# Pre-norm masked graph attention layer, then pre-norm adjacency convolution layer with residuals

A Trainium2 kernel in raw Bass, and a series of changes to it. Each change is traced through the code, then its result is given.

The kernel streams 64 batches through a software pipeline: in step `i`, attention runs for batch `i`, batch `i + 1` is normalised, and batches `i - 1` and `i - 2` pass through the output projection and the second layer. Each step has four slots, one per pair of heads, numbered `g = i * PAIRS + c`. In the steps the tensor engine forms each fp32 product from high and low F32R halves with three matmuls; the scalar engine writes the high half and the vector engine writes the low half. Dense products rotate over three PSUM banks, while scores, transposed probabilities and attention output have banks of their own. Every engine runs its own instruction stream, and semaphore counts order them.

## The reference

~~~python
import numpy as np
import jax
import jax.numpy as jnp
def _softmax(x, axis=-1):
    return jax.nn.softmax(x, axis=axis)
def _gelu(x):
    return jax.nn.gelu(x, approximate=True)
def _silu(x):
    return jax.nn.silu(x)
def _sigmoid(x):
    return jax.nn.sigmoid(x)
def _layernorm(x, axis=-1, eps=1e-5):
    m = jnp.mean(x, axis=axis, keepdims=True)
    v = jnp.var(x, axis=axis, keepdims=True)
    return (x - m) / jnp.sqrt(v + eps)
def _scatter_add(tgt, idx, src, axis=0):
    return tgt.at[idx].add(src)
def _segment_sum(src, seg, n):
    return jax.ops.segment_sum(src, seg, n)
kernel_name = 'mk_adj_preln_d2_adj_512_b2dbd4'
def setup_inputs(seed: int = 0):
    np.random.seed(seed)
    _w = jnp.asarray
    def _rec_inputs():
        import jax
        import jax.numpy as jnp
        _gk = jax.random.key(seed)
        x = -0.0002928 + 1 * jax.random.normal(jax.random.fold_in(_gk, 1), (64, 256, 512), jnp.float32)
        _w = (1.0 + jnp.arange(256, dtype=jnp.float32)) ** -0.5
        _w = _w / _w.mean()
        _pij = jnp.clip(0.03125 * _w[:, None] * _w[None, :], 0.0, 1.0)
        _a = jax.random.uniform(jax.random.fold_in(_gk, 2), (256, 256)) < _pij
        _af = _a.astype(jnp.float32)
        adj = _af
        return x, adj
    x, adj = _rec_inputs()
    def _L0_gnn_setup():
        import jax, jax.numpy as jnp
        import numpy as np
        B, N, D, H = (4, 2048, 512, 8)
        HD = D // H
        key = jax.random.key(seed)
        ks = jax.random.split(key, 10)
        x = jax.random.normal(ks[0], (B, N, D), dtype=jnp.float32)
        adj = (jax.random.uniform(ks[1], (N, N)) < 0.1).astype(jnp.float32)
        s = 1.0 / np.sqrt(D)
        Wq = jax.random.normal(ks[2], (D, D), dtype=jnp.float32) * s
        Wk = jax.random.normal(ks[3], (D, D), dtype=jnp.float32) * s
        Wv = jax.random.normal(ks[4], (D, D), dtype=jnp.float32) * s
        Wo = jax.random.normal(ks[5], (D, D), dtype=jnp.float32) * s
        bq = jnp.zeros((D,), jnp.float32)
        bk = jnp.zeros((D,), jnp.float32)
        bv = jnp.zeros((D,), jnp.float32)
        bo = jnp.zeros((D,), jnp.float32)
        return {'x': x, 'adj': adj, 'Wq': Wq, 'bq': bq, 'Wk': Wk, 'bk': bk, 'Wv': Wv, 'bv': bv, 'Wo': Wo, 'bo': bo}
    _L0_gnn_all = _L0_gnn_setup()
    _L0_gnn_in = {k: v for k, v in _L0_gnn_all.items() if k in ('Wq', 'bq', 'Wk', 'bk', 'Wv', 'bv', 'Wo', 'bo', )}
    del _L0_gnn_all
    def _L1_gnn_setup():
        import jax, jax.numpy as jnp
        import numpy as np
        B, N, D, O = (8, 4096, 512, 512)
        key = jax.random.key(seed)
        k1, k2, k3, k4 = jax.random.split(key, 4)
        x = jax.random.normal(k1, (B, N, D), dtype=jnp.float32)
        adj = jax.random.uniform(k2, (N, N), dtype=jnp.float32)
        weight = jax.random.normal(k3, (D, O), dtype=jnp.float32) * 0.02
        bias = jax.random.normal(k4, (O,), dtype=jnp.float32) * 0.02
        return {'x': x, 'adj': adj, 'weight': weight, 'bias': bias}
    _L1_gnn_all = _L1_gnn_setup()
    _L1_gnn_in = {k: v for k, v in _L1_gnn_all.items() if k in ('weight', 'bias', )}
    del _L1_gnn_all
    return {
        "x": x,
        "adj": adj,
        "L0_gnn_Wq": _L0_gnn_in["Wq"],
        "L0_gnn_bq": _L0_gnn_in["bq"],
        "L0_gnn_Wk": _L0_gnn_in["Wk"],
        "L0_gnn_bk": _L0_gnn_in["bk"],
        "L0_gnn_Wv": _L0_gnn_in["Wv"],
        "L0_gnn_bv": _L0_gnn_in["bv"],
        "L0_gnn_Wo": _L0_gnn_in["Wo"],
        "L0_gnn_bo": _L0_gnn_in["bo"],
        "L1_gnn_weight": _L1_gnn_in["weight"],
        "L1_gnn_bias": _L1_gnn_in["bias"],
    }
def reference(x, adj, L0_gnn_Wq, L0_gnn_bq, L0_gnn_Wk, L0_gnn_bk, L0_gnn_Wv, L0_gnn_bv, L0_gnn_Wo, L0_gnn_bo, L1_gnn_weight, L1_gnn_bias):
    import jax
    import jax.numpy as jnp
    def _L0_gnn_ref(x, adj, Wq, bq, Wk, bk, Wv, bv, Wo, bo):
        import jax, jax.numpy as jnp
        import numpy as np
        B, N, D, H = (4, 2048, 512, 8)
        HD = D // H
        b, n, d = x.shape
        q = (x @ Wq + bq).reshape(b, n, H, HD)
        k = (x @ Wk + bk).reshape(b, n, H, HD)
        v = (x @ Wv + bv).reshape(b, n, H, HD)
        scores = jnp.einsum('bqhd,bkhd->bhqk', q, k) / jnp.sqrt(jnp.float32(HD))
        scores = scores + (1.0 - adj)[None, None, :, :] * -1000000000.0
        attn = jax.nn.softmax(scores, axis=-1)
        out = jnp.einsum('bhqk,bkhd->bqhd', attn, v).reshape(b, n, d)
        return out @ Wo + bo
    def _L1_gnn_ref(x, adj, weight, bias):
        import jax, jax.numpy as jnp
        import numpy as np
        B, N, D, O = (8, 4096, 512, 512)
        y = jnp.einsum('nm,bmd->bnd', adj, x)
        out = jnp.einsum('bnd,do->bno', y, weight) + bias
        return out
    h = jnp.maximum(_layernorm(x, axis=-1), 0.0)
    x = x + _L0_gnn_ref(h, adj, L0_gnn_Wq, L0_gnn_bq, L0_gnn_Wk, L0_gnn_bk, L0_gnn_Wv, L0_gnn_bv, L0_gnn_Wo, L0_gnn_bo)
    h = jnp.maximum(_layernorm(x, axis=-1), 0.0)
    x = x + _L1_gnn_ref(h, adj, L1_gnn_weight, L1_gnn_bias)
    return x
_drawn_inputs = setup_inputs
def setup_inputs(seed=0):
    import zlib
    import numpy as np
    out = dict(_drawn_inputs(seed))
    spreads = {'L0_gnn_bq': (0.0, 0.8),
     'L0_gnn_bk': (0.0, 0.8),
     'L0_gnn_bv': (0.0, 0.1),
     'L0_gnn_bo': (0.0, 0.1)}
    factors = {'L1_gnn_bias': 7.348}
    for name, (base, spread) in spreads.items():
        noise = np.random.default_rng([zlib.crc32(name.encode()), seed]).standard_normal(out[name].shape)
        drawn = base * np.exp(spread * noise) if base else spread * noise
        out[name] = jnp.asarray(drawn.astype(out[name].dtype))
    for name, factor in factors.items():
        out[name] = (out[name] * factor).astype(out[name].dtype)
    return out
~~~

## The kernel

This version passes the check below.

~~~python
from contextlib import ExitStack
import concourse.bass as bass
from concourse import mybir
F32 = mybir.dt.float32
F32R = mybir.dt.float32r
ALU = mybir.AluOpType
ACT = mybir.ActivationFunctionType
P = 128
EPS = 1e-5
MASK = 1e9
HUGE = 3.0e38
def adjacency_layers(nc, x, adj, Wq, bq, Wk, bk, Wv, bv, Wo, bo, W1, b1, out):
    NB, N, D = x.shape
    H = 8
    HD = D // H
    NT = N // P
    DC = D // P
    PAIRS = H // 2
    RING = 4
    SCALE = 1.0 / HD ** 0.5
    assert HD * 2 == P and PAIRS == DC and N * 2 == D and SCALE == 0.125
    FIRST, END = 2, NB - 2
    assert (END - FIRST) % RING == 0
    FILLS = [
        (0, "qk", 0), (0, "v", 0), (0, "v", 1),
        (1, "qk", 0), (1, "wo", 0), (1, "wo", 1),
        (2, "qk", 0), (2, "ht", 0), (2, "ht", 1), (2, "w1", 0), (2, "w1", 1),
        (3, "qk", 0), (3, "y", 0), (3, "y", 1),
    ]
    LAG = {"v": 0, "wo": 1, "ht": -1, "w1": 2, "y": 1}
    BANKS = 3
    STAGES = 2
    def exists(batch):
        return not isinstance(batch, int) or 0 <= batch < NB
    def pair_exists(g):
        return not isinstance(g, int) or 0 <= g < NB * PAIRS
    def fill_count(i, f):
        slot, kind, part = FILLS[f]
        if kind == "qk":
            g = i * PAIRS + (slot + 1)
            return g + 1 if pair_exists(g) else None
        n = i - LAG[kind]
        return n * 2 + (part + 1) if exists(n) else None
    def fills_of(i, slot):
        return [f for f, fill in enumerate(FILLS) if fill[0] == slot and fill_count(i, f) is not None]
    def bank_user_before(i, f):
        bank, k, t = f % BANKS, f, i
        while True:
            k -= 1
            if k < 0:
                k, t = len(FILLS) - 1, t - 1
                if isinstance(t, int) and t < -1:
                    return None
            if k % BANKS == bank and fill_count(t, k) is not None:
                return FILLS[k][1], fill_count(t, k)
    def times(eng, step):
        for i in range(-1, FIRST):
            step(i, i % RING)
        with eng.Fori(0, (END - FIRST) // RING) as m:
            for j in range(RING):
                step(m * RING + (FIRST + j), (FIRST + j) % RING)
        for i in range(END, NB + 2):
            step(i, i % RING)
    with ExitStack() as ctx:
        def sb(name, shape, dt=F32):
            return ctx.enter_context(nc.sbuf_tensor(name, shape, dt))
        def sem(name):
            return ctx.enter_context(nc.semaphore(name))
        def split_pair(name, shape):
            return sb(name + "_hi", shape, F32R), sb(name + "_lo", shape, F32R)
        wq, wk, wv, wo, w1 = (split_pair(n, [P, DC, D]) for n in ("wq", "wk", "wv", "wo", "w1"))
        adjT = split_pair("adjT", [P, NT, N])
        mask = sb("mask", [P, NT, N])
        cbias = sb("cbias", [P, D])
        obias = sb("obias", [P, D])
        ident = sb("ident", [P, P])
        stage = sb("stage", [P, STAGES, DC, D])
        bias_rows = sb("bias_rows", [3 * DC, P])
        bias_cols = sb("bias_cols", [P, 3 * DC])
        bqs = sb("bqs", [P, DC])
        ones = sb("ones", [1, P])
        nhalf, eps = sb("nhalf", [P, NT]), sb("eps", [P, NT])
        xr = sb("xr", [P, RING, NT, D])
        h = sb("h", [P, NT, D])
        hT = split_pair("hT", [P, DC, N])
        qT = split_pair("qT", [P, 2, N])
        kT = split_pair("kT", [P, 2, N])
        v = split_pair("v", [P, 2, NT, D])
        logit = sb("logit", [P, 2, NT, N])
        adjn = logit[:, 0, :, :]
        bvb = logit[:, 1, :, :].rearrange("p a (b c) -> p (a b) c", c=P)
        low = sb("low", [P, 2 * NT])
        prob = sb("prob", [P, 2, NT, N])
        rows = prob[0:1, :, :, :].rearrange("p a b c -> p a (b c)")
        total = sb("total", [P, 2 * NT])
        rtotal = sb("rtotal", [P, 2 * NT])
        pT = split_pair("pT", [P, 2, NT, N])
        oT = split_pair("oT", [P, DC, N])
        z = sb("z", [P, NT, D])
        h2 = split_pair("h2", [P, NT, D])
        yT = split_pair("yT", [P, DC, N])
        st1 = sb("st1", [P, NT, 6]); mv1 = sb("mv1", [P, NT, 2]); rs1 = sb("rs1", [P, NT]); ve1 = sb("ve1", [P, NT])
        st2 = sb("st2", [P, NT, 6]); mv2 = sb("mv2", [P, NT, 2]); rs2 = sb("rs2", [P, NT]); ve2 = sb("ve2", [P, NT])
        def bank(name):
            return ctx.enter_context(nc.psum_tensor(name, [P, 512], F32))
        dense = [bank(f"dense{b}") for b in range(BANKS)]
        score = [bank(f"score{e}") for e in range(2)]
        probT = [bank(f"probT{e}") for e in range(2)]
        attn = bank("attn")
        x_loaded = [sem(f"x_loaded{r}") for r in range(RING)]
        x_stored = [sem(f"x_stored{r}") for r in range(RING)]
        w_loaded = [sem(f"w_loaded{n}") for n in range(5)]
        adj_loaded, bias_loaded = sem("adj_loaded"), sem("bias_loaded")
        ident_ready, ones_ready, powers_ready = sem("ident_ready"), sem("ones_ready"), sem("powers_ready")
        w_hi, w_lo = sem("w_hi"), sem("w_lo")
        adj_turned, adj_hi, adj_lo = sem("adj_turned"), sem("adj_hi"), sem("adj_lo")
        mask_ready, bias_ready = sem("mask_ready"), sem("bias_ready")
        bias_turned, bias_cols_ready = sem("bias_turned"), sem("bias_cols_ready")
        bias_filled, cbias_ready = sem("bias_filled"), sem("cbias_ready")
        KINDS = ("qk", "v", "wo", "ht", "w1", "y")
        filled = {k: sem(f"{k}_filled") for k in KINDS}
        hi_done = {k: sem(f"{k}_hi_done") for k in ("qk", "v", "ht", "y")}
        drained = {k: sem(f"{k}_drained") for k in KINDS}
        score_filled, logit_ready, exp_done = sem("score_filled"), sem("logit_ready"), sem("exp_done")
        rtotal_ready, prob_ready = sem("rtotal_ready"), sem("prob_ready")
        probT_filled, pT_hi_done, pT_ready = sem("probT_filled"), sem("pT_hi_done"), sem("pT_ready")
        attn_filled, oT_hi_done, oT_ready = sem("attn_filled"), sem("oT_hi_done"), sem("oT_ready")
        stats1, mv1_ready, rs1_ready, h_ready, xc_ready = (sem(n) for n in ("stats1", "mv1_ready", "rs1_ready", "h_ready", "xc_ready"))
        stats2, mv2_ready, rs2_ready, z_ready, xb_ready = (sem(n) for n in ("stats2", "mv2_ready", "rs2_ready", "z_ready", "xb_ready"))
        var1_ready, var2_ready = sem("var1_ready"), sem("var2_ready")
        h2_hi_done, h2_ready = sem("h2_hi_done"), sem("h2_ready")
        def f32(ap):
            return ap.bitcast(F32)
        WEIGHTS = [(wq, Wq, -SCALE), (wk, Wk, 1.0), (wv, Wv, 1.0), (wo, Wo, 1.0), (w1, W1, 1.0)]
        block = ctx.enter_context(nc.Block())
        @block.sync
        def _(sp):
            def load_x(b, r):
                sp.dma_start(xr[:, r, :, :], x[b].rearrange("(t p) d -> p t d", p=P)).then_inc(x_loaded[r], 16)
            def load_w(n):
                sp.dma_start(stage[:, n % STAGES, :, :], WEIGHTS[n][1].rearrange("(c p) n -> p c n", p=P)).then_inc(w_loaded[n], 16)
            load_x(0, 0)
            load_w(0)
            load_w(1)
            sp.dma_start(adjn[:, :, :], adj.rearrange("(t p) m -> p t m", p=P)).then_inc(adj_loaded, 16)
            load_x(1, 1)
            for n in range(STAGES, len(WEIGHTS)):
                sp.wait_ge(w_lo, n - 1)
                if n == 3 + 1:
                    load_x(2, 2)
                    load_x(3, 3)
                load_w(n)
            def step(i, r):
                if exists(i - 2):
                    sp.wait_ge(drained["w1"], (i - 2) * NT + NT)
                    s = (r - 2) % RING
                    sp.dma_start(out[i - 2].rearrange("(t p) d -> p t d", p=P), xr[:, s, :, :]).then_inc(x_stored[s], 16)
                    if exists(i + 2):
                        sp.wait_ge(x_stored[s], (i - 2) * 4 + (16 - 4 * s))
                        load_x(i + 2, s)
            times(sp, step)
            for s in range(RING):
                sp.wait_ge(x_stored[s], 16 * (NB // RING))
        @block.gpsimd
        def _(pool):
            for n, b in enumerate((bq, bk, bv)):
                pool.dma_start(bias_rows[n * DC:(n + 1) * DC, :], b.rearrange("(c p) -> c p", p=P)).then_inc(bias_loaded, 16)
            pool.dma_start(rows[:, 0, :], bo.rearrange("(a n) -> a n", a=1)).then_inc(bias_loaded, 16)
            pool.dma_start(rows[:, 1, :], b1.rearrange("(a n) -> a n", a=1)).then_inc(bias_loaded, 16)
            pool.memset(nhalf[:, :], -0.5).then_inc(powers_ready, 1)
            pool.memset(eps[:, :], EPS).then_inc(powers_ready, 1)
            pool.memset(ident[:, :], 0.0).then_inc(ident_ready, 1)
            pool.memset(ones[:, :], 1.0).then_inc(ones_ready, 1)
            pool.wait_ge(ident_ready, 1)
            pool.affine_select(out=ident[:, :], in_=ident[:, :], compare_op=ALU.not_equal, fill=1.0,
                               base=0, pattern=[[-1, P]], channel_multiplier=1).then_inc(ident_ready, 1)
            pool.wait_ge(powers_ready, 2)
            def norm_scale(mv, mv_ready, ve, var_ready, rs, rs_ready, n):
                pool.wait_ge(mv_ready, (n + 1) * NT)
                pool.tensor_tensor(ve[:, :], mv[:, :, 1], eps[:, :], ALU.add).then_inc(var_ready, 1)
                pool.wait_ge(var_ready, n + 1)
                pool.tensor_tensor(rs[:, :], ve[:, :], nhalf[:, :], ALU.pow).then_inc(rs_ready, 1)
            def step(i, r):
                for c in range(PAIRS):
                    g = i * PAIRS + c
                    if pair_exists(g):
                        for e in range(2):
                            if e == 0:
                                pool.wait_ge(rtotal_ready, g + 1)
                            pool.tensor_tensor(
                                prob[:, e, :, :], prob[:, e, :, :],
                                rtotal[:, e * NT:(e + 1) * NT].unsqueeze(2).to_broadcast((P, NT, N)),
                                ALU.mult).then_inc(prob_ready, 1)
                    if c == 0 and exists(i + 1):
                        norm_scale(mv1, mv1_ready, ve1, var1_ready, rs1, rs1_ready, i + 1)
                    if c == 1 and exists(i + 1):
                        pool.wait_ge(h_ready, (i + 2) * NT)
                        if isinstance(i, int) and i == -1:
                            pool.wait_ge(cbias_ready, 1)
                        s = (r + 1) % RING
                        for t in range(NT):
                            pool.tensor_tensor(xr[:, s, t, :], xr[:, s, t, :], cbias[:, :], ALU.add).then_inc(xc_ready, 1)
                    if c == 1 and exists(i - 1):
                        norm_scale(mv2, mv2_ready, ve2, var2_ready, rs2, rs2_ready, i - 1)
                    if c == 2 and exists(i - 1):
                        pool.wait_ge(z_ready, i * NT)
                        s = (r - 1) % RING
                        for t in range(NT):
                            pool.tensor_tensor(xr[:, s, t, :], xr[:, s, t, :], obias[:, :], ALU.add).then_inc(xb_ready, 1)
            times(pool, step)
        @block.scalar
        def _(act):
            for n, (w, _, scale) in enumerate(WEIGHTS):
                act.wait_ge(w_loaded[n], 16)
                act.activation(w[0][:, :, :], stage[:, n % STAGES, :, :], ACT.Copy, scale=scale).then_inc(w_hi, 1)
                if n == 0:
                    act.wait_ge(adj_turned, 1)
                    act.activation(adjT[0][:, :, :].rearrange("p a b -> p (a b)"), score[0][:, :], ACT.Copy).then_inc(adj_hi, 1)
            act.wait_ge(bias_ready, 1)
            def hi_of_fill(i, r, f):
                slot, kind, part = FILLS[f]
                if kind not in hi_done:
                    return
                acc = dense[f % BANKS]
                count = fill_count(i, f)
                act.wait_ge(filled[kind], count)
                if kind == "qk":
                    c, ring = (slot + 1) % PAIRS, (slot + 1) % 2
                    act.activation(qT[0][:, ring, :], acc[:, 0:N], ACT.Identity, bias=bqs[:, c:c + 1])
                    act.activation(kT[0][:, ring, :], acc[:, N:2 * N], ACT.Identity,
                                   bias=bias_cols[:, DC + c:DC + c + 1]).then_inc(hi_done[kind], 1)
                elif kind == "v":
                    act.activation(v[0][:, r % 2, part, :], acc[:, :], ACT.Copy).then_inc(hi_done[kind], 1)
                elif kind == "ht":
                    act.activation(hT[0][:, 2 * part:2 * part + 2, :].rearrange("p a b -> p (a b)"), acc[:, :],
                                   ACT.Relu).then_inc(hi_done[kind], 1)
                elif kind == "y":
                    act.activation(yT[0][:, 2 * part:2 * part + 2, :].rearrange("p a b -> p (a b)"), acc[:, :],
                                   ACT.Copy).then_inc(hi_done[kind], 1)
            def step(i, r):
                for c in range(PAIRS):
                    g = i * PAIRS + c
                    if pair_exists(g - 1):
                        for e in range(2):
                            act.wait_ge(probT_filled, (g - 1) * 2 + (e + 1))
                            act.activation(pT[0][:, e, :, :].rearrange("p a b -> p (a b)"), probT[e][:, :],
                                           ACT.Copy).then_inc(pT_hi_done, 1)
                    if pair_exists(g):
                        for e in range(2):
                            for t in range(NT):
                                k = e * NT + t
                                act.wait_ge(logit_ready, g * 2 * NT + (k + 1))
                                act.activation(prob[:, e, t, :], logit[:, e, t, :], ACT.Exp, bias=low[:, k:k + 1],
                                               scale=-1.0, accum_out=total[:, k:k + 1]).then_inc(exp_done, 1)
                    for f in fills_of(i, c):
                        hi_of_fill(i, r, f)
                    if c == 2 and exists(i - 1):
                        act.wait_ge(z_ready, i * NT)
                        for t in range(NT):
                            act.activation(h2[0][:, t, :], z[:, t, :], ACT.Relu).then_inc(h2_hi_done, 1)
                    if pair_exists(g - 1):
                        act.wait_ge(attn_filled, g)
                        co = (c - 1) % PAIRS
                        for e in range(2):
                            act.activation(oT[0][e * HD:(e + 1) * HD, co, :], attn[0:HD, e * N:(e + 1) * N],
                                           ACT.Copy).then_inc(oT_hi_done, 1)
            times(act, step)
        @block.vector
        def _(dve):
            def lo(out_lo, acc, hi, inc, op0=ALU.add, scalar=0.0):
                return dve.scalar_tensor_tensor(out=out_lo, in0=acc, scalar=scalar, in1=hi, op0=op0,
                                                op1=ALU.subtract).then_inc(inc, 1)
            dve.wait_ge(bias_turned, 1)
            dve.tensor_copy(bias_cols[:, :], score[1][:, 0:3 * DC]).then_inc(bias_cols_ready, 1)
            dve.wait_ge(bias_cols_ready, 1)
            dve.tensor_scalar(bqs[:, :], bias_cols[:, 0:DC], -SCALE, None, ALU.mult).then_inc(bias_ready, 1)
            dve.tensor_copy(bvb[:, :, :], bias_cols[:, 2 * DC:3 * DC].unsqueeze(2).to_broadcast((P, DC, P))).then_inc(bias_ready, 1)
            for n, (w, _, scale) in enumerate(WEIGHTS):
                dve.wait_ge(w_hi, n + 1)
                dve.scalar_tensor_tensor(out=w[1][:, :, :].rearrange("p a b -> p (a b)"),
                                         in0=stage[:, n % STAGES, :, :].rearrange("p a b -> p (a b)"), scalar=scale,
                                         in1=f32(w[0][:, :, :]).rearrange("p a b -> p (a b)"),
                                         op0=ALU.mult, op1=ALU.subtract).then_inc(w_lo, 1)
                if n == 0:
                    dve.tensor_scalar(mask[:, :, :], adjn[:, :, :], -1.0, 1.0, ALU.mult, ALU.add).then_inc(mask_ready, 1)
                    dve.wait_ge(mask_ready, 1)
                    dve.tensor_scalar(mask[:, :, :], mask[:, :, :], MASK, None, ALU.mult).then_inc(mask_ready, 1)
                    dve.wait_ge(adj_hi, 1)
                    lo(adjT[1][:, :, :].rearrange("p a b -> p (a b)"), score[0][:, :],
                       f32(adjT[0][:, :, :]).rearrange("p a b -> p (a b)"), adj_lo)
                if n == 3:
                    dve.wait_ge(bias_filled, 2)
                    dve.tensor_copy(cbias[:, :], dense[0][:, :]).then_inc(cbias_ready, 1)
                    dve.tensor_copy(obias[:, :], dense[1][:, :]).then_inc(cbias_ready, 1)
            def statistics(src, st, stats, n):
                for t in range(NT):
                    dve.bn_stats(st[:, t, :], src[:, t, :]).then_inc(stats, 1)
                dve.wait_ge(stats, (n + 1) * NT)
            def mean_variance(st, mv, mv_ready):
                for t in range(NT):
                    dve.bn_aggr(mv[:, t, :], st[:, t, :]).then_inc(mv_ready, 1)
            def normalise(dst, src, mv, rs, done):
                for t in range(NT):
                    dve.tensor_scalar(dst[:, t, :], src[:, t, :], mv[:, t, 0:1], rs[:, t:t + 1],
                                      ALU.subtract, ALU.mult).then_inc(done, 1)
            def drain_fill(i, r, f):
                slot, kind, part = FILLS[f]
                acc = dense[f % BANKS]
                count = fill_count(i, f)
                if kind in hi_done:
                    dve.wait_ge(hi_done[kind], count)
                else:
                    dve.wait_ge(filled[kind], count)
                if kind == "qk":
                    c, ring = (slot + 1) % PAIRS, (slot + 1) % 2
                    dve.scalar_tensor_tensor(out=qT[1][:, ring, :], in0=acc[:, 0:N], scalar=bqs[:, c:c + 1],
                                             in1=f32(qT[0][:, ring, :]), op0=ALU.add, op1=ALU.subtract)
                    dve.scalar_tensor_tensor(out=kT[1][:, ring, :], in0=acc[:, N:2 * N], scalar=bias_cols[:, DC + c:DC + c + 1],
                                             in1=f32(kT[0][:, ring, :]), op0=ALU.add, op1=ALU.subtract)\
                       .then_inc(drained[kind], 1)
                elif kind == "v":
                    lo(v[1][:, r % 2, part, :], acc[:, :], f32(v[0][:, r % 2, part, :]), drained[kind])
                elif kind == "ht":
                    lo(hT[1][:, 2 * part:2 * part + 2, :].rearrange("p a b -> p (a b)"), acc[:, :],
                       f32(hT[0][:, 2 * part:2 * part + 2, :]).rearrange("p a b -> p (a b)"), drained[kind], op0=ALU.max)
                elif kind == "y":
                    lo(yT[1][:, 2 * part:2 * part + 2, :].rearrange("p a b -> p (a b)"), acc[:, :],
                       f32(yT[0][:, 2 * part:2 * part + 2, :]).rearrange("p a b -> p (a b)"), drained[kind])
                elif kind == "wo":
                    s = (r - 1) % RING
                    dve.wait_ge(xc_ready, count)
                    dve.tensor_tensor(xr[:, s, part, :], acc[:, :], xr[:, s, part, :], ALU.add).then_inc(drained[kind], 1)
                elif kind == "w1":
                    s = (r - 2) % RING
                    dve.wait_ge(xb_ready, count)
                    dve.tensor_tensor(xr[:, s, part, :], acc[:, :], xr[:, s, part, :], ALU.add).then_inc(drained[kind], 1)
            def step(i, r):
                for c in range(PAIRS):
                    g = i * PAIRS + c
                    if pair_exists(g):
                        dve.wait_ge(mask_ready, 2)
                    if pair_exists(g - 1):
                        for e in range(2):
                            if e == 1 and pair_exists(g):
                                dve.wait_ge(score_filled, g + 1)
                            dve.wait_ge(pT_hi_done, (g - 1) * 2 + (e + 1))
                            lo(pT[1][:, e, :, :].rearrange("p a b -> p (a b)"), probT[e][:, :],
                               f32(pT[0][:, e, :, :]).rearrange("p a b -> p (a b)"), pT_ready)
                    if pair_exists(g):
                        if not pair_exists(g - 1):
                            dve.wait_ge(score_filled, g + 1)
                        for e in range(2):
                            for t in range(NT):
                                k = e * NT + t
                                dve.tensor_tensor_reduce(
                                    out=logit[:, e, t, :], in0=score[e][:, t * N:(t + 1) * N], in1=mask[:, t, :],
                                    scale=1.0, scalar=HUGE, op0=ALU.add, op1=ALU.min,
                                    accum_out=low[:, k:k + 1]).then_inc(logit_ready, 1)
                    fills = fills_of(i, c)
                    for f in fills:
                        if FILLS[f][1] == "qk":
                            drain_fill(i, r, f)
                    if pair_exists(g):
                        dve.wait_ge(exp_done, (g + 1) * 2 * NT)
                        dve.reciprocal(rtotal[:, :], total[:, :]).then_inc(rtotal_ready, 1)
                    if c == 0 and exists(i + 1):
                        n, s = i + 1, (r + 1) % RING
                        dve.wait_ge(x_loaded[s], n * 4 + (16 - 4 * s))
                        statistics(xr[:, s, :, :], st1, stats1, n)
                    if c == 1 and exists(i + 1):
                        s = (r + 1) % RING
                        dve.wait_ge(rs1_ready, i + 2)
                        normalise(h, xr[:, s, :, :], mv1, rs1, h_ready)
                    if c == 2 and exists(i - 1):
                        s = (r - 1) % RING
                        dve.wait_ge(rs2_ready, i)
                        normalise(z, xr[:, s, :, :], mv2, rs2, z_ready)
                    for f in fills:
                        if FILLS[f][1] != "qk":
                            drain_fill(i, r, f)
                    if c == 0 and exists(i + 1):
                        mean_variance(st1, mv1, mv1_ready)
                    if c == 1 and exists(i - 1):
                        s = (r - 1) % RING
                        dve.wait_ge(drained["wo"], i * NT)
                        statistics(xr[:, s, :, :], st2, stats2, i - 1)
                    if c == 2 and exists(i - 1):
                        for t in range(NT):
                            dve.wait_ge(h2_hi_done, (i - 1) * NT + (t + 1))
                            lo(h2[1][:, t, :], z[:, t, :], f32(h2[0][:, t, :]), h2_ready, op0=ALU.max)
                    if pair_exists(g - 1):
                        co = (c - 1) % PAIRS
                        dve.wait_ge(oT_hi_done, g * 2)
                        for e in range(2):
                            lo(oT[1][e * HD:(e + 1) * HD, co, :], attn[0:HD, e * N:(e + 1) * N],
                               f32(oT[0][e * HD:(e + 1) * HD, co, :]), oT_ready)
                    if c == 1 and exists(i - 1):
                        mean_variance(st2, mv2, mv2_ready)
            times(dve, step)
        @block.tensor
        def _(pe):
            def three(acc, a, b, first, last):
                pe.matmul(acc, a[0], b[0], start=first, stop=False)
                pe.matmul(acc, a[0], b[1], start=False, stop=False)
                return pe.matmul(acc, a[1], b[0], start=False, stop=last)
            def half(pair, *index):
                return pair[0][index], pair[1][index]
            ALL = slice(None)
            def cols(k, width=P):
                return slice(k * width, (k + 1) * width)
            pe.wait_ge(adj_loaded, 16)
            pe.wait_ge(ident_ready, 2)
            for t in range(NT):
                for m in range(NT):
                    mm = pe.transpose(score[0][:, m * N + t * P:m * N + (t + 1) * P], adjn[:, t, cols(m)], ident[:, :])
            mm.then_inc(adj_turned, 1)
            pe.wait_ge(bias_loaded, 5 * 16)
            pe.transpose(score[1][:, 0:3 * DC], bias_rows[:, :], ident[0:3 * DC, 0:3 * DC]).then_inc(bias_turned, 1)
            pe.wait_ge(ones_ready, 1)
            pe.matmul(dense[1][:, :], ones[:, :], rows[:, 1, :], start=True, stop=True).then_inc(bias_filled, 1)
            pe.matmul(dense[0][:, :], ones[:, :], rows[:, 0, :], start=True, stop=False)
            pe.wait_ge(bias_ready, 2)
            pe.wait_ge(w_loaded[3], 16)
            for c in range(DC):
                mm = pe.matmul(dense[0][:, :], bvb[:, c, :], stage[:, 3 % STAGES, c, :], start=False, stop=(c == DC - 1))
            mm.then_inc(bias_filled, 1)
            pe.wait_ge(cbias_ready, 2)
            def fill(i, r, f):
                slot, kind, part = FILLS[f]
                acc = dense[f % BANKS]
                before = bank_user_before(i, f)
                if before:
                    pe.wait_ge(drained[before[0]], before[1])
                static = isinstance(i, int)
                if kind == "qk":
                    if static and i == -1:
                        pe.wait_ge(w_lo, 2)
                    if slot == 3:
                        pe.wait_ge(drained["ht"], (i + 2) * 2)
                    c = (slot + 1) % PAIRS
                    for w, at in ((wq, 0), (wk, N)):
                        for k in range(DC):
                            mm = three(acc[:, at:at + N], half(w, ALL, k, cols(c)), half(hT, ALL, k, ALL),
                                       k == 0, k == DC - 1)
                elif kind == "v":
                    if static and i == 0:
                        pe.wait_ge(w_lo, 3)
                    for k in range(DC):
                        mm = three(acc[:, :], half(hT, ALL, k, cols(part)), half(wv, ALL, k, ALL), k == 0, k == DC - 1)
                elif kind == "ht":
                    if part == 0:
                        pe.wait_ge(h_ready, (i + 2) * NT)
                    for k in range(2):
                        for t in range(NT):
                            mm = pe.transpose(acc[:, k * N + t * P:k * N + (t + 1) * P],
                                              h[:, t, cols(2 * part + k)], ident[:, :])
                elif kind == "wo":
                    if part == 0:
                        pe.wait_ge(oT_ready, i * H)
                    if static and i == 1:
                        pe.wait_ge(w_lo, 4)
                    for k in range(DC):
                        mm = three(acc[:, :], half(oT, ALL, k, cols(part)), half(wo, ALL, k, ALL), k == 0, k == DC - 1)
                elif kind == "y":
                    if part == 0:
                        pe.wait_ge(h2_ready, i * NT)
                    if static and i == 1:
                        pe.wait_ge(adj_lo, 1)
                    for k in range(2):
                        for t in range(NT):
                            mm = three(acc[:, k * N:(k + 1) * N], half(h2, ALL, t, cols(2 * part + k)),
                                       half(adjT, ALL, t, ALL), t == 0, t == NT - 1)
                elif kind == "w1":
                    if part == 0:
                        pe.wait_ge(drained["y"], (i - 1) * 2)
                    if static and i == 2:
                        pe.wait_ge(w_lo, 5)
                    for k in range(DC):
                        mm = three(acc[:, :], half(yT, ALL, k, cols(part)), half(w1, ALL, k, ALL), k == 0, k == DC - 1)
                mm.then_inc(filled[kind], 1)
            def step(i, r):
                for c in range(PAIRS):
                    g = i * PAIRS + c
                    if pair_exists(g - 1):
                        for e in range(2):
                            if pair_exists(g - 2):
                                pe.wait_ge(pT_ready, (g - 2) * 2 + (e + 1))
                            pe.wait_ge(prob_ready, (g - 1) * 2 + (e + 1))
                            for t in range(NT):
                                for m in range(NT):
                                    mm = pe.transpose(probT[e][:, m * N + t * P:m * N + (t + 1) * P],
                                                      prob[:, e, t, cols(m)], ident[:, :])
                            mm.then_inc(probT_filled, 1)
                    if pair_exists(g):
                        pe.wait_ge(drained["qk"], g + 1)
                        if pair_exists(g - 1):
                            pe.wait_ge(logit_ready, g * 2 * NT)
                        else:
                            pe.wait_ge(adj_lo, 1)
                        for t in range(NT):
                            for n, (qa, ka) in enumerate(((0, 0), (0, 1), (1, 0))):
                                for e in range(2):
                                    rowsl = slice(e * HD, (e + 1) * HD)
                                    mm = pe.matmul(score[e][:, t * N:(t + 1) * N], qT[qa][rowsl, c % 2, cols(t)],
                                                   kT[ka][rowsl, c % 2, :], start=(n == 0), stop=(n == 2))
                        mm.then_inc(score_filled, 1)
                    for f in fills_of(i, c):
                        fill(i, r, f)
                    if pair_exists(g - 1):
                        if pair_exists(g - 2):
                            pe.wait_ge(oT_ready, (g - 1) * 2)
                        co = (c - 1) % PAIRS
                        ring = (r if c else r - 1) % 2
                        if c == 1:
                            pe.wait_ge(drained["v"], i * NT + NT)
                        for e in range(2):
                            pe.wait_ge(pT_ready, (g - 1) * 2 + (e + 1))
                            for t in range(NT):
                                mm = three(attn[0:HD, e * N:(e + 1) * N], half(v, ALL, ring, t, cols(2 * co + e, HD)),
                                           half(pT, ALL, e, t, ALL), t == 0, t == NT - 1)
                        mm.then_inc(attn_filled, 1)
            times(pe, step)
_INS = ["x", "adj", "L0_gnn_Wq", "L0_gnn_bq", "L0_gnn_Wk", "L0_gnn_bk", "L0_gnn_Wv", "L0_gnn_bv",
        "L0_gnn_Wo", "L0_gnn_bo", "L1_gnn_weight", "L1_gnn_bias"]
def kernel(**inputs):
    import numpy as _np
    import concourse.bacc as _bacc
    from concourse import mybir as _mybir
    from concourse.bass_utils import run_bass_kernel_spmd as _run
    nc = _bacc.Bacc("TRN2", target_bir_lowering=False, num_devices=1)
    arrays, args = {}, []
    for name in _INS:
        a = _np.ascontiguousarray(inputs[name])
        arrays[f"in_{name}_dram"] = a
        args.append(nc.dram_tensor(f"in_{name}_dram", a.shape, _mybir.dt.from_np(a.dtype), kind="ExternalInput").ap())
    shape = tuple(inputs["x"].shape)
    args.append(nc.dram_tensor("out_0_dram", shape, _mybir.dt.float32, kind="ExternalOutput").ap())
    adjacency_layers(nc, *args)
    r = _run(nc, [arrays], core_ids=[0])
    return r.results[0]["out_0_dram"]
~~~

## The check

Each version is built for the chip and then run in the instruction-level simulator with its race detector on. The run must end, and the outputs must be finite and agree with the reference within bounds. A version can fail by a data race (a PSUM bank conflict among them), a semaphore race, a deadlock, NaN or inf, wrong values, a read of memory that it has not written, or a refusal by the build. The simulator fills memory that was never written with NaN and refuses most reads of bytes that still belong to an earlier tile.

## Change 1, to the kernel above

~~~diff
--- before.py
+++ after.py
@@ -390,8 +390,8 @@
                             lo(h2[1][:, t, :], z[:, t, :], f32(h2[0][:, t, :]), h2_ready, op0=ALU.max)
                     if pair_exists(g - 1):
                         co = (c - 1) % PAIRS
-                        dve.wait_ge(oT_hi_done, g * 2)
-                        for e in range(2):
+                        for e in range(2):
+                            dve.wait_ge(oT_hi_done, (g - 1) * 2 + (e + 1))
                             lo(oT[1][e * HD:(e + 1) * HD, co, :], attn[0:HD, e * N:(e + 1) * N],
                                f32(oT[0][e * HD:(e + 1) * HD, co, :]), oT_ready)
                     if c == 1 and exists(i - 1):
~~~

The single wait on `oT_hi_done` before both low halves of `oT` becomes one wait per `e`, each at its own count. Two things are to be checked: whether the count `(g - 1) * 2 + (e + 1)` is reached only after the scalar engine has written that half of `oT[0]`, and whether the vector and scalar engines' accesses to the `attn` bank stay safe relative to each other.

`oT_hi_done` receives two increments per pair, one attached to each `ACT.Copy` that writes `oT[0][e * HD:(e + 1) * HD, co, :]`. Before pair `g - 1` it stands at `(g - 1) * 2`. The value `(g - 1) * 2 + (e + 1)` therefore appears only when half `e` of `oT[0]` has been written, so the count is right for the data.

`attn` is one `[P, 512]` F32 tensor, 2048 bytes per partition, which is a whole bank. Both halves use partitions 0 to 63: columns 0 to 255 for `e = 0`, columns 256 to 511 for `e = 1`. At `g = 1` the vector engine is released at count 1, and its first `lo` reads `attn[0:HD, 0:N]`. The scalar engine's second copy reads the other columns and raises the count to 2 only when it finishes, which that `lo` has not awaited.

The Trainium skill (PSUM — Partial Sum Buffer) bars two engines from one bank and quadrant at once, reads and disjoint columns included. These two reads are unordered in quadrants 0 and 1 of that bank.

Verdict: it fails with a data race.

Result: the version failed with a data race.

~~~text
PsumBankConflict: PSUM bank conflict (core 0): DVE READ(attn) and the earlier Activation READ(attn) both use PSUM bank 7, partitions 0-31, and nothing orders them: the earlier instruction is Activation instruction #28 and engine DVE is only synchronized with Activation instructions through #27. Two engines may not access one 2048-byte PSUM bank within the same 32-partition quadrant at the same time, reads included and whether or not their bytes overlap (here partitions 0-63 on Activation and 0-63 on DVE): the bank is one single-ported RAM per partition and the hardware does not arbitrate. On trn2 the NEFF runs to completion and NRT reports TRAINIUM_NC_ERROR_TYPE_PSUM_COLLISION (NRT_EXEC_COMPLETED_WITH_ERR, code 1004), a colliding read can return corrupted data and a colliding Activation or DVE write is mostly dropped; measured for every pairing of a PE write, an Activation read or write and a DVE read or write in one block, clean across quadrants and across banks. Order the two with a semaphore wait, or put them on different banks. (neuron-cc's scheduler fences such pairs, in a pass concourse does not run; Tile serializes the accesses to each PSUM bank.)
[cut]
~~~

## Change 2, to the kernel above

~~~diff
--- before.py
+++ after.py
@@ -337,18 +337,14 @@
             def step(i, r):
                 for c in range(PAIRS):
                     g = i * PAIRS + c
-                    if pair_exists(g):
-                        dve.wait_ge(mask_ready, 2)
                     if pair_exists(g - 1):
                         for e in range(2):
-                            if e == 1 and pair_exists(g):
-                                dve.wait_ge(score_filled, g + 1)
                             dve.wait_ge(pT_hi_done, (g - 1) * 2 + (e + 1))
                             lo(pT[1][:, e, :, :].rearrange("p a b -> p (a b)"), probT[e][:, :],
                                f32(pT[0][:, e, :, :]).rearrange("p a b -> p (a b)"), pT_ready)
                     if pair_exists(g):
-                        if not pair_exists(g - 1):
-                            dve.wait_ge(score_filled, g + 1)
+                        dve.wait_ge(score_filled, g + 1)
+                        dve.wait_ge(mask_ready, 2)
                         for e in range(2):
                             for t in range(NT):
                                 k = e * NT + t
~~~

The vector engine's waits on `score_filled` and `mask_ready` move after both `lo` calls for `pT[1]`, and `score_filled` is awaited once for every pair. Two things are to be checked: whether `pT_hi_done` alone orders each `lo` write of `pT[1]` after the tensor engine's reads of the previous pair, and whether every `tensor_tensor_reduce` runs after its `score` banks and `mask` are complete.

In slot `g` the tensor engine issues the transposes of pair `g - 1` first and that pair's `attn` matmuls last. The matmuls that read `pT` of pair `g - 2` thus stand in slot `g - 1`, ahead of those transposes, and the Trainium skill (TensorE: Matmul & The Clock Gate) states that matmuls complete in program order. `probT_filled` at `(g - 1) * 2 + (e + 1)` therefore implies those reads are over. The scalar engine awaits it before raising `pT_hi_done`, and each `lo` awaits `pT_hi_done`, so its write of `pT[1]` is ordered.

`score_filled` rises once per pair, on the last of 12 score matmuls, so `g + 1` covers both `score` banks of pair `g`. `mask_ready` gets its second increment from the multiplication by `MASK`, so count 2 means a finished `mask`. Both waits precede every `tensor_tensor_reduce`. The following pair's score matmuls await four `logit_ready` increments more, which keeps the banks still while they are read. Pair `g`'s own matmuls need `drained["qk"]` and `logit_ready` counts raised in slot `g - 1`, so the later wait closes no circle.

Verdict: it passes the check.

Result: the version passed the check.

## Change 3, on top of change 2

~~~diff
--- before.py
+++ after.py
@@ -337,14 +337,18 @@
             def step(i, r):
                 for c in range(PAIRS):
                     g = i * PAIRS + c
+                    if pair_exists(g):
+                        dve.wait_ge(mask_ready, 2)
                     if pair_exists(g - 1):
                         for e in range(2):
+                            if e == 1 and pair_exists(g):
+                                dve.wait_ge(score_filled, g + 1)
                             dve.wait_ge(pT_hi_done, (g - 1) * 2 + (e + 1))
                             lo(pT[1][:, e, :, :].rearrange("p a b -> p (a b)"), probT[e][:, :],
                                f32(pT[0][:, e, :, :]).rearrange("p a b -> p (a b)"), pT_ready)
                     if pair_exists(g):
+                        dve.wait_ge(mask_ready, 2)
                         dve.wait_ge(score_filled, g + 1)
-                        dve.wait_ge(mask_ready, 2)
                         for e in range(2):
                             for t in range(NT):
                                 k = e * NT + t
~~~

The vector engine again waits on `mask_ready` before the `pT[1]` work and on `score_filled` before its second half, while the later waits remain, in swapped order. Two things are to be checked: whether the tensor engine can raise `score_filled` to `g + 1` without the `pT_ready` increment that follows that wait, and whether the repeated waits use counts that are reached and stay reached.

For pair `g` the tensor engine raises `score_filled` after the transposes of pair `g - 1` and 12 score matmuls. The transposes await `pT_ready` at `(g - 2) * 2 + (e + 1)`, which are pair `g - 2`'s increments, made by the vector engine in slot `g - 1`. They also await `prob_ready`, which follows the `rtotal_ready` increment of that same slot. The matmuls await `drained["qk"]` at `g + 1` and `logit_ready` at `g * 2 * NT`, both likewise raised in slot `g - 1`. None of these is the `pT_ready` increment of pair `g - 1`, `e = 1`, that the new wait precedes; the `attn` matmuls needing that one come later in the tensor engine's stream. No circle forms.

`mask_ready` reaches 2 in the vector engine's preamble, before any step. `score_filled` gains one per pair and nothing in the kernel lowers either semaphore. Both `score_filled` waits use `g + 1`, so the second finds its count already met, and the swapped order changes nothing. At `g = 0` no previous pair exists, and the later `score_filled` wait alone orders the reductions after their matmuls. After the last pair `pair_exists(g)` is false, so no wait asks for a count beyond the final one.

Verdict: it passes the check.

Result: the version passed the check.

## Change 4, on top of change 2

~~~diff
--- before.py
+++ after.py
@@ -292,11 +292,11 @@
                     dve.wait_ge(bias_filled, 2)
                     dve.tensor_copy(cbias[:, :], dense[0][:, :]).then_inc(cbias_ready, 1)
                     dve.tensor_copy(obias[:, :], dense[1][:, :]).then_inc(cbias_ready, 1)
-            def statistics(src, st, stats, n):
+            def statistics(src, st, stats, mv, mv_ready, n):
                 for t in range(NT):
                     dve.bn_stats(st[:, t, :], src[:, t, :]).then_inc(stats, 1)
+                dve.wait_ge(mask_ready, 2)
                 dve.wait_ge(stats, (n + 1) * NT)
-            def mean_variance(st, mv, mv_ready):
                 for t in range(NT):
                     dve.bn_aggr(mv[:, t, :], st[:, t, :]).then_inc(mv_ready, 1)
             def normalise(dst, src, mv, rs, done):
@@ -343,8 +343,8 @@
                             lo(pT[1][:, e, :, :].rearrange("p a b -> p (a b)"), probT[e][:, :],
                                f32(pT[0][:, e, :, :]).rearrange("p a b -> p (a b)"), pT_ready)
                     if pair_exists(g):
-                        dve.wait_ge(score_filled, g + 1)
-                        dve.wait_ge(mask_ready, 2)
+                        if not pair_exists(g - 1):
+                            dve.wait_ge(score_filled, g + 1)
                         for e in range(2):
                             for t in range(NT):
                                 k = e * NT + t
@@ -362,7 +362,7 @@
                     if c == 0 and exists(i + 1):
                         n, s = i + 1, (r + 1) % RING
                         dve.wait_ge(x_loaded[s], n * 4 + (16 - 4 * s))
-                        statistics(xr[:, s, :, :], st1, stats1, n)
+                        statistics(xr[:, s, :, :], st1, stats1, mv1, mv1_ready, n)
                     if c == 1 and exists(i + 1):
                         s = (r + 1) % RING
                         dve.wait_ge(rs1_ready, i + 2)
@@ -374,24 +374,20 @@
                     for f in fills:
                         if FILLS[f][1] != "qk":
                             drain_fill(i, r, f)
-                    if c == 0 and exists(i + 1):
-                        mean_variance(st1, mv1, mv1_ready)
                     if c == 1 and exists(i - 1):
                         s = (r - 1) % RING
                         dve.wait_ge(drained["wo"], i * NT)
-                        statistics(xr[:, s, :, :], st2, stats2, i - 1)
+                        statistics(xr[:, s, :, :], st2, stats2, mv2, mv2_ready, i - 1)
                     if c == 2 and exists(i - 1):
                         for t in range(NT):
                             dve.wait_ge(h2_hi_done, (i - 1) * NT + (t + 1))
                             lo(h2[1][:, t, :], z[:, t, :], f32(h2[0][:, t, :]), h2_ready, op0=ALU.max)
                     if pair_exists(g - 1):
                         co = (c - 1) % PAIRS
-                        dve.wait_ge(oT_hi_done, g * 2)
-                        for e in range(2):
+                        for e in range(2):
+                            dve.wait_ge(oT_hi_done, (g - 1) * 2 + (e + 1))
                             lo(oT[1][e * HD:(e + 1) * HD, co, :], attn[0:HD, e * N:(e + 1) * N],
                                f32(oT[0][e * HD:(e + 1) * HD, co, :]), oT_ready)
-                    if c == 1 and exists(i - 1):
-                        mean_variance(st2, mv2, mv2_ready)
             times(dve, step)
         @block.tensor
         def _(pe):
~~~

The `bn_aggr` calls move into `statistics` with the `mask_ready` wait, `score_filled` is awaited only when no previous pair exists, and `oT_hi_done` is awaited per `e`. Two things are to be checked: whether the `mask_ready` wait in `statistics` precedes the first read of `mask`, and whether each pair's `tensor_tensor_reduce` is ordered after the matmuls that fill its `score` banks.

`statistics` is first called at `i = -1`, `c = 0`, where `exists(i + 1)` holds for batch 0. Its `dve.wait_ge(mask_ready, 2)` therefore stands in the vector engine's stream before step 0, where the first `tensor_tensor_reduce` reads `mask`. Two increments and a wait for 2: `mask` is complete for every later read.

`score_filled` is now awaited only under `if not pair_exists(g - 1)`, which means at `g = 0`. At `g = 1` the vector engine's last wait before the reductions is `pT_hi_done` at 2. That count follows `probT_filled` at 2, raised by the second set of transposes of pair 0. The 12 score matmuls of pair 1 stand after those transposes in the tensor engine's stream, so nothing the vector engine has awaited covers them. Its read of `score[0]` and the matmuls' writes to that bank are unordered on all 128 partitions, and the reduction can also take old or partial scores.

The per-`e` wait on `oT_hi_done` is a second fault: it leaves the scalar engine's `e = 1` read of `attn` unordered with the vector engine's `e = 0` read. It lies later in the same step, so the `score[0]` conflict is met first.

Verdict: it fails with a data race.

Result: the version failed with a data race.

~~~text
PsumBankConflict: PSUM bank conflict (core 0): DVE READ(score0) and the earlier PE WRITE(score0) both use PSUM bank 3, partitions 0-31, and nothing orders them: the earlier instruction is PE instruction #122 and engine DVE is only synchronized with PE instructions through #111. Two engines may not access one 2048-byte PSUM bank within the same 32-partition quadrant at the same time, reads included and whether or not their bytes overlap (here partitions 0-127 on PE and 0-127 on DVE): the bank is one single-ported RAM per partition and the hardware does not arbitrate. On trn2 the NEFF runs to completion and NRT reports TRAINIUM_NC_ERROR_TYPE_PSUM_COLLISION (NRT_EXEC_COMPLETED_WITH_ERR, code 1004), a colliding read can return corrupted data and a colliding Activation or DVE write is mostly dropped; measured for every pairing of a PE write, an Activation read or write and a DVE read or write in one block, clean across quadrants and across banks. Order the two with a semaphore wait, or put them on different banks. (neuron-cc's scheduler fences such pairs, in a pass concourse does not run; Tile serializes the accesses to each PSUM bank.)
[cut]
~~~
